# A change to a kernel

A Trainium2 kernel in raw Bass. Each change is traced through the code before it is run; then its result is given, and at the end why.

## The inputs

The reference program's inputs, by name, type and shape:

~~~text
x: float32 [32, 128, 128]
ctx_1024: float32 [32, 128, 128]
L0_xattn_Wq: float32 [128, 128]
L0_xattn_bq: float32 [128]
L0_xattn_Wk: float32 [128, 128]
L0_xattn_bk: float32 [128]
L0_xattn_Wv: float32 [128, 128]
L0_xattn_bv: float32 [128]
L0_xattn_Wo: float32 [128, 128]
L0_xattn_bo: float32 [128]
L0_ffn_conf_w: float32 [8, 128]
L0_ffn_conf_b: float32 [8]
L0_ffn_gate_w: float32 [8, 512, 128]
L0_ffn_up_w: float32 [8, 512, 128]
L0_ffn_down_w: float32 [8, 128, 512]
L0_ffn_wealth: float32 [8]
~~~

## The kernel

This version passes the check below. Parts that the changes do not touch are left out, as marked.

~~~python
from contextlib import ExitStack
import concourse.bass as bass
from concourse import mybir
ALU = mybir.AluOpType
ACT = mybir.ActivationFunctionType
AX_X = mybir.AxisListType.X
F32 = mybir.dt.float32
F16 = mybir.dt.float16
BF16 = mybir.dt.bfloat16
U32 = mybir.dt.uint32
I32 = mybir.dt.int32
P = 128
WSCALE = 64.0
EPS = 1e-5
def attention_moe_kernel(nc, x_tok, ctx_t, qk_pack, vo_pack, w_pack, out_tok):
    L, NB, D = x_tok.shape
    E, _, I3 = w_pack.shape
    I = I3 // 3
    H, HD = 16, D // 16
    UB = 4
    UNITS = NB // UB
    UT = UB * L
    CH = 64
    NCH = UB * L // CH
    RG = 4
    RJ = 2 * RG
    SPAN = L + CH
    IC = I // P
    HC = IC // 2
    TOP = 2
    NT = NB * L
    TB = 2
    TT = TB * P
    REGION = NT + TT
    ROW = D + 2
    BLOCKS = (NT * TOP + E * (P - 1)) // P
    SINGLES = E + 1
    PAIRS = -(-(BLOCKS - SINGLES) // TB)
    TILES = PAIRS + SINGLES
    FULL_UNITS = UNITS - 2
    FULL = (FULL_UNITS * UT * TOP - E * (TT - 1)) // TT
    LATER = TILES - FULL
    LATER_PAIRS = PAIRS - FULL
    SEGS = 2 * E
    FAR = 4.0 * NT
    assert L == P and D == P and E == UNITS and HD == 8 and L == 2 * CH
    with ExitStack() as ctx:
        def sb(name, shape, dt=F32):
            return ctx.enter_context(nc.sbuf_tensor(name, shape, dt))
        def sem(name):
            return ctx.enter_context(nc.semaphore(name))
        ident = sb("ident", [P, P])
        causal = sb("causal", [P, CH])
        headmask = sb("headmask", [P, 4])
        headsel = sb("headsel", [P, RG, 4])
        ones = sb("ones", [P, P])
        minus_half = sb("minus_half", [P, UB])
        minus_one = sb("minus_one", [P, UB])
# ... lines 59 to 77 left out
        rstd1 = sb("rstd1", [P, UB])
# ... lines 79 to 86 left out
        Z = sb("Z", [P, UT])
# ... lines 88 to 108 left out
        before = sb("before", [P, E], BF16)
# ... lines 110 to 134 left out
        blocks_u = sb("blocks_u", [1, E], U32)
        seg_u = sb("seg_u", [1, SEGS], U32)
        seg = sb("seg", [1, SEGS])
        seg_to = sb("seg_to", [1, SEGS])
        seg_base = sb("seg_base", [1, SEGS + 1])
        seg_step = sb("seg_step", [1, SEGS])
        seg_cols = sb("seg_cols", [1, SEGS])
        single_no = sb("single_no", [1, SINGLES])
        single_from = sb("single_from", [1, 1])
        block_at = sb("block_at", [1, LATER])
        passed = sb("passed", [1, LATER, SEGS])
        passed_by = sb("passed_by", [1, LATER, SEGS])
        tile_row = sb("tile_row", [1, LATER])
        tile_col = sb("tile_col", [1, LATER])
        row_at = sb("row_at", [1, TILES], I32)
        cols_at = sb("cols_at", [1, 1 + TILES], I32)
        w_raw = [sb(f"w_raw{i}", [P, 3, I]) for i in range(2)]
        W = 3 * IC * P
        w_hi = sb("w_hi", [P, E * W], F16)
        w_lo = sb("w_lo", [P, E * W], F16)
        METAS = 8
        row_meta = sb("row_meta", [P, METAS, TB, 2])
        row_number = row_meta[:].rearrange("p m s c -> p (m s c)").bitcast(U32).rearrange("p (m s c) -> p m s c", m=METAS, s=TB)
        xgT = sb("xgT", [P, 4, 2, TT], F16)
        silu = sb("silu", [P, 2, HC * TT])
        silu_warm = sb("silu_warm", [P, 1])
        hid = sb("hid", [P, 2, HC * TT])
        hid_hi = sb("hid_hi", [P, 2, 2, HC * TT], F16)
        hid_lo = Kexp[0][:].rearrange("p c j s -> p (c j s)").bitcast(F16)[:, 0:4 * HC * TT].rearrange("p (k q t) -> p k q t", k=2, q=2)
        y_sb = sb("y_sb", [P, 4, TB, P])
        def halves_of(held, n):
            dims = " ".join("abcd"[:len(held.shape) - 1])
            flat = held[:].rearrange(f"p {dims} -> p ({dims})").bitcast(F16)
            return [flat[:, j * 2 * W1:(j + 1) * 2 * W1] for j in range(n)]
        W1 = 3 * I
        single_more = sb("single_more", [P, 2, 2 * W1], F16)
        single_w = (halves_of(w_raw[0], 1) + halves_of(w_raw[1], 1) + halves_of(Pm, 2)
                    + halves_of(Vexp[0], 1) + halves_of(Vexp[1], 1) + halves_of(Kexp[1], 1)
                    + [single_more[:, j, :] for j in range(2)])
        assert len(single_w) == SINGLES
        BACK = UNITS // 2 * UB * TOP * P
        y_back = [w[:, 0:2 * BACK].bitcast(F32).rearrange("p (u b s d) -> p u b s d", u=UNITS // 2, b=UB, s=TOP)
                  for w in (w_hi, w_lo)]
        by_expert = nc.dram_tensor("by_expert", (E * REGION + TT, ROW), F32, kind="Internal").ap()
        by_expert_halves = by_expert.bitcast(F16)
        by_token = nc.dram_tensor("by_token", (NT * TOP, D), F32, kind="Internal").ap()
        low_banks = [ctx.enter_context(nc.psum_tensor(f"bank{i}", [P, 512], F32)) for i in range(2)]
        scores4 = ctx.enter_context(nc.psum_tensor("scores4", [P, RG, 512], F32))
        high_banks = [ctx.enter_context(nc.psum_tensor(f"bank{i}", [P, 512], F32)) for i in range(6, 8)]
        bank = [b[:] for b in low_banks] + [scores4[:, r, :] for r in range(RG)] + [b[:] for b in high_banks]
        score_groups = scores4[:, :, 0:2 * SPAN].rearrange("p r (j t) -> p r j t", j=2)
        qk_loaded = sem("qk_loaded")
        const_loaded = sem("const_loaded")
        const_made = sem("const_made")
        const_dve = sem("const_dve")
        x_loaded = [sem(f"x_loaded{i}") for i in range(2)]
# ... lines 191 to 194 left out
        ve1_done = sem("ve1_done")
        rstd1_done = sem("rstd1_done")
        shift1_done = sem("shift1_done")
        xhat_done = sem("xhat_done")
        xT_ps = sem("xT_ps")
        xT_copied = sem("xT_copied")
# ... lines 201 to 269 left out
        FULL_TABLE = 11
        TABLE = 22
        ROWS_AT = 19
        N_EARLY = 12
        N_MADE = 32
        def units(engine, body):
            for u in range(UNITS):
                body(u, u % 2)
        def tiles(engine, step, ahead=0):
            for i in range(TILES + ahead):
                step(i, i % 4)
        def size(i):
            return 1 if isinstance(i, int) and i >= PAIRS else TB
        def blocks(i):
            return TB * i if not isinstance(i, int) else TB * min(i, PAIRS) + max(0, i - PAIRS)
        def half_slot(i, q):
            return q if size(i) == TB else blocks(i) % 2
        def stored_before(i):
            return 16 * TB * (i // 4) if not isinstance(i, int) else 16 * sum(size(j) for j in range(i % 4, i, 4))
        def meta_free(i):
            return 16 * sum(size(j) for j in range(i % 4, i - METAS + 1, 4))
        def at_least(i, n):
            return not isinstance(i, int) or i >= n
        def before_end(i, n=TILES):
            return not isinstance(i, int) or i < n
        def value_bank(u, half):
            if first(u):
                return bank[7 - half]
            return bank[7] if u == 1 and half == 0 else bank[1 - half]
        def tail_bank(u):
            return bank[4] if last(u) else bank[7]
        def first(u):
            return isinstance(u, int) and u == 0
        def last(u):
            return isinstance(u, int) and u == UNITS - 1
        @block.sync
        def _(sp):
            def load_unit(u, par):
                if not (isinstance(u, int) and u < 2):
                    sp.wait_ge(x_loaded[par], 16 * ((u - par) // 2) if isinstance(u, int) else 16 * (u // 2))
                sp.dma_start(x_all[:, bass.ds(u * UB, UB), :], x_tok[:, bass.ds(u * UB, UB), :]).then_inc(x_loaded[par], 16)
                if not (isinstance(u, int) and u < 2):
                    sp.wait_ge(v_ps, 2 * (u - 1))
                    sp.wait_ge(k_ps, u - 1)
                sp.dma_start(cT[par][:], ctx_t[:, bass.ds(u * NCH, NCH), :]).then_inc(ctx_loaded[par], 16)
            def load_w(u, par):
                if not (isinstance(u, int) and u < 2):
                    sp.wait_ge(wlo_done, 3 * (u - 1))
                sp.dma_start(w_raw[par][:], w_pack[bass.ds(u, 1), :, :].rearrange("o p (m i) -> p (o m) i", m=3)).then_inc(w_loaded[par], 16)
# ... lines 319 to 324 left out
            for u in range(2, UNITS):
                load_unit(u, u % 2)
                load_w(u, u % 2)
            sp.wait_ge(const_made, N_MADE)
            pad_rows = pad_row[:].unsqueeze(1).to_broadcast([P, TB, ROW])
            sp.dma_start(by_expert[E * REGION:E * REGION + TT, :].rearrange("(s p) r -> p s r", s=TB), pad_rows).then_inc(padded, 16)
            def pad():
                sp.wait_ge(pad_at_done, 1)
                for e in range(E):
                    at = sp.value_load(pad_at[0:1, e:e + 1], min_val=e * REGION, max_val=e * REGION + NT)
                    sp.dma_start(by_expert[bass.ds(at, TT), :].rearrange("(s p) r -> p s r", s=TB), pad_rows).then_inc(padded, 16)
# ... lines 336 to 354 left out
            SINGLE_AT = FULL + 1
            def load_single(j):
                if j == 0:
                    sp.wait_ge(table, TABLE)
                    sp.wait_ge(av_done, UB * UNITS)
                col = sp.value_load(cols_at[0:1, 1 + PAIRS + j:2 + PAIRS + j], min_val=0, max_val=(E - 1) * 3 * I)
                held = single_w[j]
                sp.dma_start(held[:, 0:W1], w_hi[:, bass.ds(col, W1)]).then_inc(single_loaded[j], 16)
                sp.dma_start(held[:, W1:2 * W1], w_lo[:, bass.ds(col, W1)]).then_inc(single_loaded[j], 16)
            def load_step(i, k):
                load_tile(i, k)
                for j in range(SINGLES):
                    if i == SINGLE_AT + 3 * j // 2:
                        load_single(j)
            tiles(sp, load_step)
            for k in range(4):
                sp.wait_ge(y_stored[k], 16 * sum(size(i) for i in range(k, TILES, 4)))
            back = by_token.rearrange("(u b t s) d -> u t b s d", u=UNITS, b=UB, s=TOP)
            for u in range(UNITS):
                sp.dma_start(y_back[u % 2][:, u // 2], back[u]).then_inc(y_loaded[u], 16)
            for u in range(UNITS):
                sp.wait_ge(out_done, u + 1)
                sp.dma_start(out_tok[:, bass.ds(u * UB, UB), :], x_all[:, bass.ds(u * UB, UB), :]).then_inc(stored, 16)
            sp.wait_ge(stored, 16 * UNITS)
        @block.gpsimd
        def _(pool):
            n_made = [0]
            def made(ins):
                ins.then_inc(const_made, 1)
                n_made[0] += 1
                pool.wait_ge(const_made, n_made[0])
            def rstd(mv_done, mv, ve, nm, ve_done, rs, rs_done, shift, shift_done, u):
                pool.wait_ge(mv_done, UB * (u + 1))
                pool.tensor_tensor(nm[:], zero[:], mv[:, :, 0], ALU.subtract).then_inc(ve_done, 1)
                pool.tensor_tensor(ve[:], mv[:, :, 1], eps[:], ALU.add).then_inc(ve_done, 1)
                pool.wait_ge(ve_done, 2 * u + 2)
                pool.tensor_tensor(rs[:], ve[:], minus_half[:], ALU.pow).then_inc(rs_done, 1)
                pool.wait_ge(rs_done, u + 1)
                pool.tensor_tensor(shift[:], nm[:], rs[:], ALU.mult).then_inc(shift_done, 1)
            def front(u):
                rstd(mv1_done, mv1, ve1, nm1, ve1_done, rstd1, rstd1_done, shift1, shift1_done, u)
            def tail(u):
                rstd(mv2_done, mv2, ve2, nm2, ve2_done, rstd2, rstd2_done, shift2, shift2_done, u)
            def tail_weights(u, par):
                pool.wait_ge(vexp_act, u + 1)
                pool.tensor_tensor(vsum[:], vexp[:], ones[:, 0:UB], ALU.add).then_inc(vsum_done, 1)
                pool.wait_ge(vsum_done, u + 1)
                pool.tensor_tensor(wts[:], vsum[:], minus_one[:], ALU.pow).then_inc(wts_done, 1)
                pool.wait_ge(wts_done, u + 1)
                if u >= 2:
                    pool.wait_ge(dispatched[par], 16 * UB * TOP * (u // 2))
                pool.tensor_tensor(token_rows[par][:, :, 0, D], wts[:], per_scale[:], ALU.mult).then_inc(weights_done, 1)
                pool.wait_ge(weights_done, TOP * u + 1)
                pool.tensor_tensor(token_rows[par][:, :, 1, D], token_rows[par][:, :, 0, D], vexp[:], ALU.mult).then_inc(weights_done, 1)
            def tail_rows(u, par):
                pool.wait_ge(row_hi_done, u + 1)
                for s in range(TOP):
                    pool.tensor_tensor(row_halves[par][:, :, s, D:2 * D], x2hat[par][:], row_halves[par][:, :, s, 0:D], ALU.subtract).then_inc(row_lo_done, 1)
                if not first(u):
                    pool.wait_ge(id_next, u)
                pool.tensor_tensor(row_ids[par][:, :, :, D + 1], pair_id[:], unit_start[:], ALU.add).then_inc(row_id_done, 1)
            def dispatch(u, batches):
                if 0 in batches:
                    pool.wait_ge(row_lo_done, TOP * (u + 1))
                    pool.wait_ge(weights_done, TOP * (u + 1))
                    pool.wait_ge(rows_to_done, u + 1)
                    pool.wait_ge(row_id_done, u + 1)
                    pool.tensor_tensor(unit_start[:], unit_start[:], unit_ids[:], ALU.add).then_inc(id_next, 1)
                for b in batches:
                    for s in range(TOP):
                        pool.indirect_dma_start(by_expert, bass.IndirectOffsetOnAxis(ap=rows_to[u % 2][:, s, b:b + 1], axis=0),
                                                token_rows[u % 2][:, b, s, :], None).then_inc(dispatched[u % 2], 16)
            def body(u, par):
                if not last(u):
                    front(u + 1)
                else:
                    dispatch(u - 2, range(UB - 1))
                if not first(u):
                    tail(u - 1)
                if u >= 2 and not last(u):
                    dispatch(u - 2, range(UB - 1))
                if u >= 2:
                    dispatch(u - 2, range(UB - 1, UB))
                if not first(u):
                    tail_weights(u - 1, 1 - par)
                    tail_rows(u - 1, 1 - par)
            made(pool.memset(ones[:], 1.0))
            made(pool.affine_select(ident[:], ones[:], [[1, P]], ALU.is_equal, 0.0, base=0, channel_multiplier=-1))
            made(pool.memset(minus_half[:], -0.5))
            made(pool.memset(eps[:], EPS))
            made(pool.memset(minus_one[:], -1.0))
            made(pool.memset(per_scale[:], 1.0 / WSCALE))
            made(pool.memset(zero[:], 0.0))
            made(pool.memset(causal[:], 1.0))
            for half in range(2):
                rows = slice(half * CH, half * CH + CH)
                made(pool.affine_select(causal[rows, :], causal[rows, :], [[1, CH]], ALU.is_ge, 0.0, base=0, channel_multiplier=-1))
            ones_h = ones[:, 0:H].rearrange("p (r j) -> p r j", r=RG)
            made(pool.affine_select(headsel[:], ones_h, [[-4 * HD, RG], [-HD, 4]], ALU.is_ge, 0.0, base=0, channel_multiplier=1))
            made(pool.affine_select(headsel[:], headsel[:], [[4 * HD, RG], [HD, 4]], ALU.is_ge, 0.0, base=HD - 1, channel_multiplier=-1))
            front(0)
            made(pool.iota(iota8[:], [[1, E]], base=0, channel_multiplier=0, allow_small_or_imprecise_dtypes=True))
            made(pool.memset(ones_b[:], 1.0))
            made(pool.affine_select(earlier[:], ones_b[:], [[1, P]], ALU.is_gt, 0.0, base=0, channel_multiplier=-1))
            made(pool.iota(region[:], [[REGION, E]], base=0, channel_multiplier=0, allow_small_or_imprecise_dtypes=True))
            made(pool.iota(pair_id[:], [[TOP * L, UB], [1, TOP]], base=0, channel_multiplier=TOP))
            made(pool.iota(full_no[:], [[TB, FULL]], base=0, channel_multiplier=0, allow_small_or_imprecise_dtypes=True))
            made(pool.memset(taken_to[:], 0.0))
            made(pool.iota(block_at[:, 0:LATER_PAIRS], [[TB, LATER_PAIRS]], base=0, channel_multiplier=0, allow_small_or_imprecise_dtypes=True))
            made(pool.iota(single_no[:], [[1, SINGLES]], base=0, channel_multiplier=0, allow_small_or_imprecise_dtypes=True))
            made(pool.iota(seg_base[:, 0:E], [[REGION, E]], base=0, channel_multiplier=0, allow_small_or_imprecise_dtypes=True))
            made(pool.memset(seg_base[:, SEGS:SEGS + 1], float(E * REGION)))
            made(pool.memset(seg_cols[:], float(3 * I)))
            made(pool.memset(seg_cols[:, E - 1:E], float(-(E - 1) * 3 * I)))
            made(pool.memset(cols_at[:, 0:1], 0))
            made(pool.memset(before[:], 0.0))
            made(pool.memset(unit_ids[:], TOP * UT))
            made(pool.memset(unit_start[:], 0))
            made(pool.memset(pad_row[:], 0.0))
            made(pool.memset(pad_row[:, D + 1:D + 2], FAR))
            made(pool.tensor_copy(pad_row[:, D + 1:D + 2].bitcast(U32), pad_row[:, D + 1:D + 2]))
            units(pool, body)
            dispatch(UNITS - 2, range(UB - 1))
            tail(UNITS - 1)
            dispatch(UNITS - 2, range(UB - 1, UB))
            def tile_step(i, k):
                pool.wait_ge(y_done, blocks(i + 1))
                for s in range(size(i)):
                    pool.indirect_dma_start(by_token, bass.IndirectOffsetOnAxis(ap=row_number[:, i % METAS, s, 1:2], axis=0),
                                            y_sb[:, k, s, :], None, bounds_check=NT * TOP - 1,
                                            oob_is_err=False).then_inc(y_stored[k], 16)
                if i == 3:
                    tail_rows(UNITS - 1, (UNITS - 1) % 2)
                if i == 4:
                    tail_weights(UNITS - 1, (UNITS - 1) % 2)
                if 5 <= i < 5 + UB:
                    dispatch(UNITS - 1, [i - 5])
            tiles(pool, tile_step)
        @block.scalar
        def _(act):
            def weights(u, par, m):
                act.wait_ge(w_loaded[par], 16 * (u // 2) + 16)
                act.activation(w_hi[:, bass.ds(u * (3 * I) + m * I, I)], w_raw[par][:, m, :], ACT.Copy, scale=WSCALE).then_inc(whi_done, 1)
            def norm(dst, u, rs, shift, done):
                for b in range(UB):
                    act.activation(dst[:, b, :], x_all[:, bass.ds(u * UB + b, 1), :].rearrange("p o d -> p (o d)"),
                                   ACT.Identity, bias=shift[:, b:b + 1], scale=rs[:, b:b + 1]).then_inc(done, 1)
            def front_norm(u):
                act.wait_ge(shift1_done, u + 1)
                if not first(u):
                    act.wait_ge(xT_ps, u)
                norm(xhat, u, rstd1, shift1, xhat_done)
            def tail_norm(u, par):
                act.wait_ge(shift2_done, u + 1)
                if u >= 2:
                    act.wait_ge(row_lo_done, TOP * (u - 1))
                norm(x2hat[par], u, rstd2, shift2, x2hat_done)
            def front_copy_x(u):
                act.wait_ge(xT_ps, u + 1)
                act.activation(xT[:], bank[0][:], ACT.Copy).then_inc(xT_copied, 1)
            def front_neg(u, m):
                ps, ready, bneg = ((bank[1], k_ps, bk_neg), (bank[0], q_ps, bq_neg))[m]
                act.wait_ge(ready, u + 1)
                act.activation(expn[:, m, :], ps[:], ACT.Relu, bias=bneg[:], scale=-1.0).then_inc(neg_done, 1)
            def front_exp(u, m):
                act.wait_ge(neg_done, 2 * u + m + 1)
                act.activation(expn[:, m, :], expn[:, m, :], ACT.Exp, scale=-1.0).then_inc(exp_done, 1)
            def front_keys(u, par, js):
                act.wait_ge(qk_done, 2 * u + 1)
                if not (isinstance(u, int) and u < 2):
                    act.wait_ge(scores_ps, UB * (u - 1))
                for j in js:
                    act.activation(Kexp[par][:, :, j, :], kT[:].rearrange("p (c s) -> p c s", s=CH), ACT.Copy,
                                   scale=headmask[:, j:j + 1]).then_inc(kexp_done, 1)
            def off_scores(u, b):
                act.wait_ge(scores_ps, UB * u + b + 1)
                if b >= 2 or not first(u):
                    act.wait_ge(av_done, UB * u + b - 1)
                act.activation(Pm[:, b % 2, :, CH:L].rearrange("p (r j) t -> p r j t", r=RG),
                               score_groups[:, :, :, CH:L], ACT.Copy).then_inc(off_done, 1)
            def tail_x2(u, par):
                act.wait_ge(x2T_ps, u + 1)
                act.activation(x2T[:], tail_bank(u), ACT.Copy).then_inc(x2T_copied, 1)
            def tail_rows(u, par):
                act.wait_ge(x2hat_done, UB * (u + 1))
                if u >= 2:
                    act.wait_ge(dispatched[par], 16 * UB * TOP * (u // 2))
                act.activation(row_halves[par][:, :, :, 0:D], x2hat[par][:].unsqueeze(2).to_broadcast([P, UB, TOP, D]), ACT.Copy).then_inc(row_hi_done, 1)
            def tail_exp1(u):
                act.wait_ge(lg_ps, u + 1)
                act.activation(conf_e[:], tail_bank(u)[:, 0:UB * E].rearrange("p (b e) -> p b e", b=UB), ACT.Exp, scale=-1.0).then_inc(lg_exp, 1)
            def tail_exp2(u):
                act.wait_ge(vdiff_done, u + 1)
                if not first(u):
                    act.wait_ge(weights_done, TOP * u)
                act.activation(vexp[:], vdiff[:], ACT.Exp).then_inc(vexp_act, 1)
            def body(u, par):
                off_scores(u, 0)
                for m in range(3):
                    weights(u, par, m)
                if not last(u):
                    front_neg(u + 1, 0)
                    front_exp(u + 1, 0)
                    front_norm(u + 1)
                off_scores(u, 1)
                if not last(u):
                    front_keys(u + 1, 1 - par, range(2))
                    front_copy_x(u + 1)
                if not first(u):
                    tail_norm(u - 1, 1 - par)
                if not last(u):
                    front_neg(u + 1, 1)
                    front_exp(u + 1, 1)
                off_scores(u, 2)
                if not first(u):
                    tail_x2(u - 1, 1 - par)
                if not last(u):
                    front_keys(u + 1, 1 - par, range(2, 4))
                if not first(u):
                    tail_exp1(u - 1)
                off_scores(u, 3)
                if not first(u):
                    tail_exp2(u - 1)
                    tail_rows(u - 1, 1 - par)
            act.wait_ge(const_dve, 5)
            front_neg(0, 0)
            front_norm(0)
            front_exp(0, 0)
            front_copy_x(0)
            front_keys(0, 0, range(2))
            front_neg(0, 1)
            front_exp(0, 1)
            units(act, body)
            def results(i, kk):
                act.wait_ge(y_ps, i + 1)
                act.wait_ge(meta_loaded[i % METAS], 16 * (i // METAS) + 16)
                if at_least(i, 4):
                    act.wait_ge(y_stored[kk], stored_before(i))
                for s in range(size(i)):
                    act.activation(y_sb[:, kk, s, :], bank[6 + kk % 2][:, s * P:(s + 1) * P], ACT.Copy,
                                   scale=row_meta[:, i % METAS, s, 0:1]).then_inc(y_done, 1)
            def silu_of(i, q):
                step = blocks(i) + q
                act.wait_ge(gate_ps, step + 1)
                if at_least(i, 1):
                    act.wait_ge(hid_done, step - 1)
                slot = half_slot(i, q)
                act.activation(silu[:, slot, :], bank[slot], ACT.Silu, scale=1.0 / WSCALE).then_inc(silu_done, 1)
            def high(i, k, q):
                act.wait_ge(hid_done, blocks(i) + q + 1)
                if at_least(i, 2):
                    act.wait_ge(y_ps, i - 1)
                slot = half_slot(i, q)
                act.activation(hid_hi[:, k % 2, slot, :], hid[:, slot, :], ACT.Copy).then_inc(hi_done, 1)
            def tile_step(i, k):
                if before_end(i):
                    silu_of(i, 0)
                    if size(i) == TB:
                        silu_of(i, 1)
# ... lines 614 to 624 left out
                if i == 3:
                    tail_rows(UNITS - 1, (UNITS - 1) % 2)
                if i == 4:
                    tail_exp2(UNITS - 1)
# ... lines 629 to 631 left out
        def _(dve):
            def stats(u, st, st_done):
                for b in range(UB):
                    dve.bn_stats(st[:, b, :], x_all[:, bass.ds(u * UB + b, 1), :].rearrange("p o d -> p (o d)")).then_inc(st_done, 1)
            def aggregate(mv, st, mv_done):
                for b in range(UB):
                    dve.bn_aggr(mv[:, b, :], st[:, b, :]).then_inc(mv_done, 1)
            def carry(i):
                dve.memset(carrier[:, i:i + 1], 0.0)
            def front_stats(u, par):
                dve.wait_ge(x_loaded[par], 16 * (u // 2) + 16)
                carry(0)
                stats(u, stats1, stats1_done)
            def front_aggregate(u):
                dve.wait_ge(stats1_done, UB * (u + 1))
                carry(1)
                aggregate(mv1, stats1, mv1_done)
            def tail_stats(u):
                dve.wait_ge(x1_done, u + 1)
                carry(2)
                stats(u, stats2, stats2_done)
            def tail_aggregate(u):
                dve.wait_ge(stats2_done, UB * (u + 1))
                carry(3)
                aggregate(mv2, stats2, mv2_done)
            def elu_k(u, par):
                dve.wait_ge(exp_done, 2 * u + 1)
                dve.scalar_tensor_tensor(kT[:], bank[1][:], bk_one[:], expn[:, 0, :], ALU.add, ALU.max).then_inc(qk_done, 1)
            def elu_q(u, par):
                dve.wait_ge(exp_done, 2 * u + 2)
                dve.scalar_tensor_tensor(qT[par][:], bank[0][:], bq_one[:], expn[:, 1, :], ALU.add, ALU.max).then_inc(qk_done, 1)
            def front_v(u, par):
                for half in range(2):
                    dve.wait_ge(v_ps, 2 * u + half + 1)
                    for a in range(2):
                        rows = slice(a * CH, a * CH + CH)
                        cs = slice(half * NCH // 2, (half + 1) * NCH // 2)
                        src = value_bank(u, half)[rows, :].rearrange("p (c g a k) -> p c g a k", g=RJ, a=2, k=HD)[:, :, :, a, :]
                        dst = Vexp[par][rows, cs, :, a * HD:(a + 1) * HD]
                        bvv = bv_b[rows, :].rearrange("p (g a k) -> p g a k", g=RJ, a=2)[:, :, a, :]
                        dve.tensor_tensor(dst, src, bvv.unsqueeze(1).to_broadcast([CH, NCH // 2, RJ, HD]), ALU.add).then_inc(vexp_done, 1)
            def front_z(u, par):
                if not first(u):
                    dve.wait_ge(o_done, u)
                for b in range(UB):
                    cols = slice(b * L, (b + 1) * L)
                    dve.tensor_tensor_scan(Z[:, cols], ones[:], qT[par][:, cols], 0.0, ALU.mult, ALU.add).then_inc(z_done, 1)
                dve.wait_ge(z_done, UB * (u + 1))
                dve.reciprocal(Z[:], Z[:]).then_inc(rz_done, 1)
            def mask_scores(u, b):
                dve.wait_ge(off_done, UB * u + b + 1)
                if b >= 2 or not first(u):
                    dve.wait_ge(av_done, UB * u + b - 1)
                for at in (0, L):
                    dve.tensor_tensor(Pm[:, b % 2, :, at:at + CH].rearrange("p (r j) t -> p r j t", r=RG),
                                      score_groups[:, :, :, at:at + CH],
                                      causal[:].unsqueeze(1).unsqueeze(1).to_broadcast([P, RG, 2, CH]), ALU.mult).then_inc(diag_done, 1)
            def tail_o(u, par):
                dve.wait_ge(av_done, UB * (u + 1))
                dve.wait_ge(rz_done, u + 1)
                dve.tensor_tensor(oT[:], bank[6][:], Z[:], ALU.mult).then_inc(o_done, 1)
            def tail_x1(u):
                dve.wait_ge(ao_ps, u + 1)
                xu = x_all[:, bass.ds(u * UB, UB), :]
                dve.tensor_tensor(xu, tail_bank(u).rearrange("p (b d) -> p b d", b=UB), xu, ALU.add).then_inc(x1_done, 1)
            ROUTER = 10
            def tail_bids(u):
                step = [ROUTER * u]
                def done(ins, wait=True):
                    ins.then_inc(router, 1)
                    step[0] = step[0] + 1
                    if wait:
                        dve.wait_ge(router, step[0])
# ... lines 705 to 713 left out
            def tail_choose(u):
                step = [ROUTER * u + 3]
                def done(ins, wait=True):
                    ins.then_inc(router, 1)
                    step[0] = step[0] + 1
                    if wait:
                        dve.wait_ge(router, step[0])
# ... lines 721 to 739 left out
            def weights(u, par, m):
                dve.wait_ge(whi_done, 3 * u + m + 1)
                cols = bass.ds(u * (3 * I) + m * I, I)
                dve.scalar_tensor_tensor(w_lo[:, cols], w_raw[par][:, m, :], WSCALE, w_hi[:, cols], ALU.mult, ALU.subtract).then_inc(wlo_done, 1)
            n_full = [0]
            def full_entry(ins):
                ins.then_inc(full_table, 1)
                n_full[0] += 1
                dve.wait_ge(full_table, n_full[0])
            row_bits = P.bit_length() - 1
            def full_segments():
                dve.wait_ge(full_ps, 1)
                full_entry(dve.tensor_copy(full_u[:], bank[0][0:1, 0:E]))
                full_entry(dve.tensor_scalar(full_u[:], full_u[:], row_bits + 1, 1, ALU.logical_shift_right, ALU.logical_shift_left))
                full_entry(dve.tensor_copy(full[:], full_u[:]))
                full_entry(dve.tensor_tensor_scan(full_to[:], ones[0:1, 0:E], full[:], 0.0, ALU.mult, ALU.add))
                full_entry(dve.tensor_scalar(full_step[:], full[:], float(-P), float(REGION), ALU.mult, ALU.add))
            def full_tiles():
# ... lines 758 to 766 left out
            def entry(ins):
                ins.then_inc(table, 1)
                n_table[0] += 1
                dve.wait_ge(table, n_table[0])
            def each(of_seg):
                return of_seg[:].unsqueeze(1).to_broadcast([1, LATER, SEGS])
            def table_taken():
                entry(dve.tensor_scalar(taken_to[:, 1:1 + E], full_to[:], float(TB * FULL), None, ALU.min))
                entry(dve.tensor_tensor(taken[:], taken_to[:, 1:1 + E], taken_to[:, 0:E], ALU.subtract))
                entry(dve.scalar_tensor_tensor(seg_base[:, 0:E], taken[:], float(P), seg_base[:, 0:E], ALU.mult, ALU.add))
            def table_segments():
                dve.wait_ge(count_ps, 1)
                entry(dve.tensor_scalar(blocks_u[:], tail_bank(UNITS - 1)[0:1, 96:96 + E], float(P - 1), None, ALU.add))
                dve.tensor_tensor(pad_at[:], tail_bank(UNITS - 1)[0:1, 96:96 + E], region[0:1, :], ALU.add).then_inc(pad_at_done, 1)
                entry(dve.tensor_scalar(seg_u[:, 0:E], blocks_u[:], row_bits + 1, 1, ALU.logical_shift_right, ALU.logical_shift_left))
                entry(dve.tensor_scalar(seg_u[:, E:SEGS], blocks_u[:], row_bits, 1, ALU.logical_shift_right, ALU.bitwise_and))
                entry(dve.tensor_copy(seg[:], seg_u[:]))
                entry(dve.tensor_tensor(seg[:, 0:E], seg[:, 0:E], taken[:], ALU.subtract))
            def table_steps():
                entry(dve.tensor_tensor_scan(seg_to[:], ones[0:1, 0:SEGS], seg[:], 0.0, ALU.mult, ALU.add))
                entry(dve.scalar_tensor_tensor(seg_base[:, E:SEGS], seg[:, 0:E], float(P), seg_base[:, 0:E], ALU.mult, ALU.add))
                entry(dve.tensor_tensor(seg_step[:], seg_base[:, 1:SEGS + 1], seg_base[:, 0:SEGS], ALU.subtract))
                entry(dve.scalar_tensor_tensor(seg_step[:], seg[:], float(-P), seg_step[:], ALU.mult, ALU.add))
                entry(dve.tensor_scalar(single_from[:], seg_to[:, E - 1:E], float(TB * LATER_PAIRS), None, ALU.min))
                entry(dve.tensor_tensor(block_at[:, LATER_PAIRS:LATER], single_no[:], single_from[:].to_broadcast([1, SINGLES]), ALU.add))
            def table_rows():
                entry(dve.tensor_tensor(passed[:], block_at[:].unsqueeze(2).to_broadcast([1, LATER, SEGS]), each(seg_to), ALU.is_ge))
                entry(dve.tensor_tensor(passed_by[:], passed[:], each(seg_step), ALU.mult))
                entry(dve.tensor_reduce(tile_row[:], passed_by[:], AX_X, ALU.add))
                entry(dve.scalar_tensor_tensor(tile_row[:], block_at[:], float(P), tile_row[:], ALU.mult, ALU.add))
            def table_columns():
                entry(dve.tensor_scalar(row_at[:, FULL:TILES], tile_row[:], seg_base[:, 0:1], float(E * REGION), ALU.add, ALU.min))
                assert n_table[0] == ROWS_AT, n_table[0]
                entry(dve.tensor_tensor(passed_by[:], passed[:], each(seg_cols), ALU.mult))
                entry(dve.tensor_reduce(tile_col[:], passed_by[:], AX_X, ALU.add))
                entry(dve.tensor_scalar(cols_at[:, 1 + FULL:1 + TILES], tile_col[:], float((E - 1) * 3 * I), None, ALU.min))
                assert n_table[0] == TABLE, n_table[0]
            def body(u, par):
                if not first(u):
                    tail_o(u - 1, 1 - par)
                if last(u):
                    full_segments()
                if first(u):
                    mask_scores(u, 0)
                elif not last(u):
                    front_stats(u + 1, 1 - par)
                    front_aggregate(u + 1)
                if not last(u):
                    front_v(u + 1, 1 - par)
                if not first(u):
                    mask_scores(u, 0)
                if last(u):
                    full_tiles()
                if not first(u):
                    tail_x1(u - 1)
                    tail_stats(u - 1)
                    tail_aggregate(u - 1)
                if not last(u):
                    elu_k(u + 1, 1 - par)
                mask_scores(u, 1)
                front_z(u, par)
                mask_scores(u, 2)
                if not last(u):
                    elu_q(u + 1, 1 - par)
                for m in range(3):
                    weights(u, par, m)
                if not first(u):
                    tail_bids(u - 1)
                    tail_choose(u - 1)
                mask_scores(u, 3)
                if not first(u):
                    tail_place(u - 1)
            def first_keys(js):
                dve.wait_ge(qk_done, 1)
                for j in js:
                    dve.tensor_scalar(Kexp[0][:, :, j, :], kT[:].rearrange("p (c s) -> p c s", s=CH), headmask[:, j:j + 1], None,
                                      ALU.mult).then_inc(kexp_done, 1)
            dve.memset(Vexp[0][:], 0.0)
            front_stats(0, 0)
            front_aggregate(0)
            dve.wait_ge(qk_loaded, 16)
            for b_c, b_n, b_1 in ((bk_c, bk_neg, bk_one), (bq_c, bq_neg, bq_one)):
                dve.tensor_scalar(b_n[:], b_c, -1.0, None, ALU.mult).then_inc(const_dve, 1)
                dve.tensor_scalar(b_1[:], b_c, 1.0, None, ALU.add).then_inc(const_dve, 1)
            dve.wait_ge(const_made, N_EARLY)
            dve.tensor_reduce(headmask[:], headsel[:].rearrange("p r j -> p j r"), AX_X, ALU.add).then_inc(const_dve, 1)
            dve.memset(Vexp[1][:], 0.0)
            dve.wait_ge(const_dve, 5)
            elu_k(0, 0)
            first_keys(range(2, 4))
            front_stats(1, 1)
            front_aggregate(1)
            elu_q(0, 0)
            dve.wait_ge(const_loaded, 16)
            front_v(0, 0)
            dve.wait_ge(const_made, N_MADE)
            units(dve, body)
            tail_o(UNITS - 1, (UNITS - 1) % 2)
            def hidden(i, k, q):
                step, slot = blocks(i) + q, half_slot(i, q)
                dve.wait_ge(silu_done, step + 1)
                dve.wait_ge(up_ps, step + 1)
                if at_least(i, 1):
                    dve.wait_ge(lo_done, step - 1)
                dve.scalar_tensor_tensor(hid[:, slot, :], bank[2 + slot], 1.0 / WSCALE, silu[:, slot, :],
                                         ALU.mult, ALU.mult).then_inc(hid_done, 1)
            def low(i, k, q):
                slot = half_slot(i, q)
                dve.wait_ge(hi_done, blocks(i) + q + 1)
                dve.tensor_tensor(hid_lo[:, k % 2, slot, :], hid[:, slot, :], hid_hi[:, k % 2, slot, :], ALU.subtract).then_inc(lo_done, 1)
            def tile_step(i, k):
                hidden(i, k, 0)
                if size(i) == TB:
                    hidden(i, k, 1)
                if i == 0:
                    tail_x1(UNITS - 1)
                for q in range(size(i)):
                    low(i, k, q)
                    if i == 4 and q == 0:
# ... lines 886 to 911 left out
        def _(pe):
            def front_transpose_x(u):
                pe.wait_ge(xhat_done, UB * (u + 1))
                if not first(u):
                    pe.wait_ge(vexp_done, 4 * u + 4)
                for b in range(UB):
                    ins = pe.transpose(bank[0][:, b * L:(b + 1) * L], xhat[:, b, :], ident[:])
                ins.then_inc(xT_ps, 1)
            def front_project_k(u, par):
                if u < 2:
                    pe.wait_ge(ctx_loaded[par], 16)
                else:
                    pe.wait_ge(vexp_done, 4 * u + 2)
                pe.matmul(bank[1], Wk_s, cT[par][:], start=True, stop=True).then_inc(k_ps, 1)
            def front_project_q(u):
                pe.wait_ge(xT_copied, u + 1)
                pe.matmul(bank[0], Wq_s, xT[:], start=True, stop=True).then_inc(q_ps, 1)
            def front_values(u, par, half):
                pe.wait_ge(ctx_loaded[par], 16 * (u // 2) + 16)
                if u == 1 and half == 0:
                    pe.wait_ge(vexp_done, 2)
                elif not first(u):
                    pe.wait_ge(qk_done, 2 * u - 1 + half)
                for c in range(half * NCH // 2, (half + 1) * NCH // 2):
                    ps = value_bank(u, half)[:, (c % 4) * P:(c % 4 + 1) * P]
                    for a in range(2):
                        ins = pe.matmul(ps[a * CH:(a + 1) * CH, :], cT[par][:, c, :], Wv_s, start=True, stop=True)
                ins.then_inc(v_ps, 1)
            def scores(u, par, b):
                if b == 0:
                    pe.wait_ge(kexp_done, 4 * (u + 1))
                    pe.wait_ge(qk_done, 2 * (u + 1))
                if b >= 1 or not first(u):
                    pe.wait_ge(diag_done, 2 * (UB * u + b))
                for j in range(2):
                    for h in range(2):
                        c = 2 * b + h
                        at, n = (0, L) if h == 0 else (L, CH)
                        for r in range(RG):
                            rows = slice(32 * r, 32 * r + 32)
                            ins = pe.matmul(scores4[:, r, j * SPAN + at:j * SPAN + at + n], Kexp[par][rows, c, 2 * j:2 * j + 2, :],
                                            qT[par][rows, c * CH:c * CH + n], start=(j == 0 and h == 0), stop=True, skip_group_check=True)
                ins.then_inc(scores_ps, 1)
            def values(u, par, b):
                if b == 0:
                    pe.wait_ge(vexp_done, 4 * (u + 1))
                    if not first(u):
                        pe.wait_ge(o_done, u)
                pe.wait_ge(diag_done, 2 * (UB * u + b + 1))
                for h in range(2):
                    c = 2 * b + h
                    at, n = (0, L) if h == 0 else (L, CH)
                    for j in range(2):
                        for r in range(RG):
                            ins = pe.matmul(bank[6][32 * r:32 * r + 32, c * CH:c * CH + n], Vexp[par][:, c, 2 * r:2 * r + 2, :].rearrange("p g k -> p (g k)")[:, 16 * j:16 * j + 32],
                                            Pm[:, b % 2, 2 * r + j, at:at + n],
                                            start=(b == 0 and h == 0 and j == 0), stop=(h == 1 and j == 1), skip_group_check=True)
                ins.then_inc(av_done, 1)
            def full_count():
                pe.wait_ge(before_done, FULL_UNITS)
                pe.matmul(bank[0][:, 0:E], ones_b[:], before[:], start=True, stop=True).then_inc(full_ps, 1)
            def tail_out(u):
                if not first(u):
                    pe.wait_ge(rows_to_done, u)
                pe.matmul(tail_bank(u).rearrange("p (b d) -> p b d", b=UB), ones[0:1, :], bo_b[0:1, :].unsqueeze(1).to_broadcast([1, UB, P]),
                          start=True, stop=False, skip_group_check=True)
                pe.wait_ge(o_done, u + 1)
                for b in range(UB):
                    ins = pe.matmul(tail_bank(u)[:, b * P:(b + 1) * P], oT[:, b * L:(b + 1) * L], Wo_s, start=False, stop=True, skip_group_check=True)
                ins.then_inc(ao_ps, 1)
            def tail_x2(u, par):
                pe.wait_ge(x2hat_done, UB * (u + 1))
                for b in range(UB):
                    ins = pe.transpose(tail_bank(u)[:, b * L:(b + 1) * L], x2hat[par][:, b, :], ident[:])
                ins.then_inc(x2T_ps, 1)
            def tail_logits(u):
                pe.wait_ge(x2T_copied, u + 1)
                pe.matmul(tail_bank(u)[:, 0:UB * E].rearrange("p (b e) -> p b e", b=UB), ones[0:1, :], cb_b[0:1, :].unsqueeze(1).to_broadcast([1, UB, E]),
                          start=True, stop=False, skip_group_check=True)
                for b in range(UB):
                    ins = pe.matmul(tail_bank(u)[:, b * E:(b + 1) * E], x2T[:, b * L:(b + 1) * L], confT, start=False, stop=True, skip_group_check=True)
                ins.then_inc(lg_ps, 1)
            def tail_rank(u):
# ... lines 995 to 997 left out
                ps = tail_bank(u)[:, 64:64 + UB * E]
                pe.matmul(ps, earlier[:], chosen[:].rearrange("p b e -> p (b e)"), start=True, stop=False, skip_group_check=True)
                for b in range(UB - 1):
                    pe.matmul(ps[:, (b + 1) * E:].rearrange("p (n e) -> p n e", e=E), ones_b[:],
                              chosen[:, b:b + 1, :].to_broadcast([P, UB - 1 - b, E]), start=False, stop=False, skip_group_check=True)
                pe.matmul(ps.rearrange("p (b e) -> p b e", b=UB), ones_b[:], before[:].unsqueeze(1).to_broadcast([P, UB, E]),
                          start=False, stop=True, skip_group_check=True).then_inc(rank_ps, 1)
            def body(u, par):
                if last(u):
                    full_count()
                if not first(u):
                    tail_out(u - 1)
                if not last(u):
                    front_project_k(u + 1, 1 - par)
                if first(u):
                    front_values(1, 1, 0)
                    front_values(1, 1, 1)
                scores(u, par, 1)
                values(u, par, 0)
                if not last(u):
                    front_transpose_x(u + 1)
                    front_project_q(u + 1)
                scores(u, par, 2)
                if not first(u):
                    tail_x2(u - 1, 1 - par)
                values(u, par, 1)
                if u < UNITS - 2:
                    front_values(u + 2, par, 0)
                if not first(u):
                    tail_logits(u - 1)
                scores(u, par, 3)
                values(u, par, 2)
                if not first(u):
                    tail_rank(u - 1)
                if u < UNITS - 2:
                    front_values(u + 2, par, 1)
                values(u, par, 3)
                if not last(u):
                    scores(u + 1, 1 - par, 0)
            pe.wait_ge(qk_loaded, 16)
            front_project_k(0, 0)
            pe.wait_ge(const_loaded, 16)
            front_values(0, 0, 0)
            pe.wait_ge(const_made, 2)
            front_transpose_x(0)
            front_project_q(0)
            front_values(0, 0, 1)
            scores(0, 0, 0)
            pe.wait_ge(const_dve, 5)
            pe.wait_ge(const_made, N_MADE)
            units(pe, body)
            def all_count():
                pe.wait_ge(before_done, UNITS)
                pe.matmul(tail_bank(UNITS - 1)[:, 96:96 + E], ones_b[:], before[:], start=True, stop=True).then_inc(count_ps, 1)
            def weights_of(i, col, at):
                if i < PAIRS:
                    return w_hi[:, bass.ds(col + at, P)], w_lo[:, bass.ds(col + at, P)]
                held = single_w[i - PAIRS]
                return held[:, at:at + P], held[:, W1 + at:W1 + at + P]
            def gate_up(i, k, col):
                if i >= PAIRS:
                    pe.wait_ge(single_loaded[i - PAIRS], 32)
                pe.wait_ge(xgT_loaded[k], 16 * (i // 4) + 16)
                n = size(i) * P
                per = IC // size(i)
                x_hi, x_lo = xgT[:, k, 0, 0:n], xgT[:, k, 1, 0:n]
                for q in range(size(i)):
                    slot = half_slot(i, q)
                    if at_least(i, 1):
                        pe.wait_ge(hid_done, blocks(i) + q - 1)
                    for m, ready in ((0, gate_ps), (1, up_ps)):
                        for c in range(per):
                            ps = bank[2 * m + slot][:, c * n:(c + 1) * n]
                            high, low = weights_of(i, col, m * I + (q * per + c) * P)
                            pe.matmul(ps, high, x_hi, start=(c == 0), stop=False, skip_group_check=True)
                            pe.matmul(ps, high, x_lo, start=False, stop=False, skip_group_check=True)
                            ins = pe.matmul(ps, low, x_hi, start=False, stop=True, skip_group_check=True)
                        ins.then_inc(ready, 1)
            def down(i, k, col):
# ... lines 1077 to 1083 left out
                for c in range(IC):
                    high, low = weights_of(i, col, 2 * I + c * P)
                    slot = half_slot(i, c // per)
                    for s in range(size(i)):
                        ps = bank[6 + k % 2][:, s * P:(s + 1) * P]
                        h = slice((c % per) * n + s * P, (c % per) * n + (s + 1) * P)
                        pe.matmul(ps, hid_hi[:, k % 2, slot, h], high, start=(c == 0 and s == 0), stop=False, skip_group_check=True)
                        pe.matmul(ps, hid_hi[:, k % 2, slot, h], low, start=False, stop=False, skip_group_check=True)
                        ins = pe.matmul(ps, hid_lo[:, k % 2, slot, h], high, start=False, stop=(c == IC - 1), skip_group_check=True)
                ins.then_inc(y_ps, 1)
            def load_cols(i, n):
                _, cols = nc.values_load_multi_w_load_instructions(
                    cols_at[0:1, bass.ds(i, n + 1)], engines=(mybir.EngineType.PE,), min_val=0, max_val=(E - 1) * 3 * I,
                    skip_runtime_bounds_check_because="the table holds min(column, (E - 1) * 3 * I)")
                return cols
# ... lines 1099 to 1116 left out
            def single_step(i, col):
                gate_up(i, i % 4, None)
                down(i - 1, (i - 1) % 4, col)
            TURN = 8
# ... lines 1121 to 1131 left out
def kernel(**inputs):
# ... lines 1133 to 1139 left out
    def rows(name):
        return _np.broadcast_to(g[name][None, :], (width, g[name].shape[0]))
    down = g["L0_ffn_down_w"]
    experts, _, inner = down.shape
# ... lines 1144 to 1154 left out
    for name, a in layout.items():
        a = _np.ascontiguousarray(a)
        arrays[f"in_{name}_dram"] = a
        args.append(nc.dram_tensor(f"in_{name}_dram", a.shape, _mybir.dt.from_np(a.dtype), kind="ExternalInput").ap())
    args.append(nc.dram_tensor("out_dram", (length, n, width), _mybir.dt.float32, kind="ExternalOutput").ap())
# ... lines 1160 to 1163 left out
~~~

## The check

Each version is built for the chip and then run in the instruction-level simulator with its race detector on. The run must end, and the outputs must be finite and agree with the reference within bounds. A version can fail by a data race, a semaphore race, a deadlock, NaN or inf, wrong values, a read of memory that it has not written, or a refusal by the build. The simulator fills memory that was never written with NaN and refuses most reads of bytes that still belong to an earlier tile.

## Change 1, to the kernel above

~~~diff
--- before.py
+++ after.py
@@ -158,6 +158,7 @@
         xgT = sb("xgT", [P, 4, 2, TT], F16)
         silu = sb("silu", [P, 2, HC * TT])
         silu_warm = sb("silu_warm", [P, 1])
+        exp_warm = sb("exp_warm", [P, 1])
         hid = sb("hid", [P, 2, HC * TT])
         hid_hi = sb("hid_hi", [P, 2, 2, HC * TT], F16)
         hid_lo = Kexp[0][:].rearrange("p c j s -> p (c j s)").bitcast(F16)[:, 0:4 * HC * TT].rearrange("p (k q t) -> p k q t", k=2, q=2)
@@ -392,6 +393,8 @@
                 pool.wait_ge(rs_done, u + 1)
                 pool.tensor_tensor(shift[:], nm[:], rs[:], ALU.mult).then_inc(shift_done, 1)
             def front(u):
+                if u == 1:
+                    pool.wait_ge(xhat_done, UB)
                 rstd(mv1_done, mv1, ve1, nm1, ve1_done, rstd1, rstd1_done, shift1, shift1_done, u)
             def tail(u):
                 rstd(mv2_done, mv2, ve2, nm2, ve2_done, rstd2, rstd2_done, shift2, shift2_done, u)
@@ -427,7 +430,9 @@
             def body(u, par):
                 if not last(u):
                     front(u + 1)
-                else:
+                if u >= 2:
+                    tail_rows(u - 2, par)
+                if last(u):
                     dispatch(u - 2, range(UB - 1))
                 if not first(u):
                     tail(u - 1)
@@ -437,7 +442,6 @@
                     dispatch(u - 2, range(UB - 1, UB))
                 if not first(u):
                     tail_weights(u - 1, 1 - par)
-                    tail_rows(u - 1, 1 - par)
             made(pool.memset(ones[:], 1.0))
             made(pool.affine_select(ident[:], ones[:], [[1, P]], ALU.is_equal, 0.0, base=0, channel_multiplier=-1))
             made(pool.memset(minus_half[:], -0.5))
@@ -474,6 +478,7 @@
             made(pool.memset(pad_row[:, D + 1:D + 2], FAR))
             made(pool.tensor_copy(pad_row[:, D + 1:D + 2].bitcast(U32), pad_row[:, D + 1:D + 2]))
             units(pool, body)
+            tail_rows(UNITS - 2, (UNITS - 2) % 2)
             dispatch(UNITS - 2, range(UB - 1))
             tail(UNITS - 1)
             dispatch(UNITS - 2, range(UB - 1, UB))
@@ -483,7 +488,7 @@
                     pool.indirect_dma_start(by_token, bass.IndirectOffsetOnAxis(ap=row_number[:, i % METAS, s, 1:2], axis=0),
                                             y_sb[:, k, s, :], None, bounds_check=NT * TOP - 1,
                                             oob_is_err=False).then_inc(y_stored[k], 16)
-                if i == 3:
+                if i == 2:
                     tail_rows(UNITS - 1, (UNITS - 1) % 2)
                 if i == 4:
                     tail_weights(UNITS - 1, (UNITS - 1) % 2)
@@ -576,14 +581,16 @@
                 if not first(u):
                     tail_exp2(u - 1)
                     tail_rows(u - 1, 1 - par)
+            act.wait_ge(const_made, 1)
+            act.activation(exp_warm[:], ones[:, 0:1], ACT.Exp)
+            front_norm(0)
             act.wait_ge(const_dve, 5)
             front_neg(0, 0)
-            front_norm(0)
+            front_copy_x(0)
             front_exp(0, 0)
-            front_copy_x(0)
-            front_keys(0, 0, range(2))
             front_neg(0, 1)
             front_exp(0, 1)
+            front_keys(0, 0, range(1))
             units(act, body)
             def results(i, kk):
                 act.wait_ge(y_ps, i + 1)
@@ -852,10 +859,11 @@
             dve.tensor_reduce(headmask[:], headsel[:].rearrange("p r j -> p j r"), AX_X, ALU.add).then_inc(const_dve, 1)
             dve.memset(Vexp[1][:], 0.0)
             dve.wait_ge(const_dve, 5)
-            elu_k(0, 0)
-            first_keys(range(2, 4))
+            dve.wait_ge(shift1_done, 1)
             front_stats(1, 1)
             front_aggregate(1)
+            elu_k(0, 0)
+            first_keys(range(1, 4))
             elu_q(0, 0)
             dve.wait_ge(const_loaded, 16)
             front_v(0, 0)
@@ -1034,11 +1042,13 @@
                 values(u, par, 3)
                 if not last(u):
                     scores(u + 1, 1 - par, 0)
+            pe.wait_ge(const_made, 2)
+            for _ in range(8):
+                pe.matmul(bank[5][:, 0:P], ident[:], ident[:], start=True, stop=True)
             pe.wait_ge(qk_loaded, 16)
             front_project_k(0, 0)
             pe.wait_ge(const_loaded, 16)
             front_values(0, 0, 0)
-            pe.wait_ge(const_made, 2)
             front_transpose_x(0)
             front_project_q(0)
             front_values(0, 0, 1)
~~~

### Trace

1. Hunks in diff order.
 - New SBUF tensor `exp_warm` [P, 1].
 - Pool `front(1)` gains a wait `xhat_done >= UB`.
 - Pool `body(u)`: `tail_rows(u - 2, par)` now follows `front`, and `tail_rows(u - 1, 1 - par)` leaves the end. The last-unit `dispatch` sits under `if last(u)`.
 - After `units`, `tail_rows(6, 0)` is added. In the tile loop, `tail_rows(7, 1)` moves from i == 3 to i == 2.
 - Scalar prologue: warm Exp from `ones`, then `front_norm(0)`, the `const_dve` wait, neg 0, copy_x, exp 0, neg 1, exp 1, and keys for j = 0 only.
 - Vector prologue: wait `shift1_done >= 1`, stats and aggregate of unit 1, `elu_k(0, 0)`, keys 1..3, `elu_q`.
 - PE prologue: `const_made >= 2` moves to the front, with eight matmuls into `bank[5][:, 0:P]`.

2. `exp_warm`: one fp32 per partition, written by ScalarE and read by nobody. Its source is `made(pool.memset(ones[:], 1.0))`, the first increment, and the wait is `const_made >= 1`. Pool waits after every `made`, so value 1 can only mean the memset finished. SBUF grows by 4 bytes of payload.

3. Scalar prologue. Can `front_norm(0)` run before its data exist? It waits `shift1_done >= 1`. Pool gives that after `rstd`, which waits `mv1_done >= 4`, which follows DVE statistics gated by `x_loaded[0] >= 16`. So x, rstd1 and shift1 are complete. `front_neg(0, 0)` needs `bk_neg`, covered by `const_dve >= 5`. `front_copy_x(0)` waits `xT_ps >= 1`; `front_exp(0, 0)` waits `neg_done >= 1`; `front_neg(0, 1)` waits `q_ps`, which PE gives only after `xT_copied`. Bank[0] is therefore written, copied, rewritten and read in sequence.

4. rstd1 and shift1 reuse. Formerly DVE reached unit 1's statistics only after `exp_done >= 1`, behind the norm on ScalarE. With `elu_k` later, could Pool `front(1)` overwrite `rs` and `shift` while norm(0) reads them? Pool now waits `xhat_done >= 4`, and each of the four norm activations increments it once on completion. Norm(1) needs `shift1_done >= 2`, which comes after, so only norm(0) can supply those four. The overwrite is ordered.

5. mv1 and stats1 reuse. DVE aggregate(1) writes mv1, which Pool's two tensor_tensors of `front(0)` read. `dve.wait_ge(shift1_done, 1)` precedes it. The shift reads nm1 and rs, and Pool waited `ve_done >= 2` for both mv1 readers before that. The same chain had `mv1_done >= 4`, so aggregate(0) has finished with stats1 before stats(1) writes it. Both reuses are closed by the new wait.

6. Keys. `kexp_done` for unit 0 receives DVE 3 (j = 1, 2, 3) plus ScalarE 1 (j = 0), total 4, as `scores(0, 0, 0)` demands. Columns j are disjoint. ScalarE waits `qk_done >= 1` for kT and already has headmask through `const_dve >= 5`; DVE has the same two waits. Could keys of unit 1 fill the count early? ScalarE `body(0)` starts with `off_scores(0, 0)`, needing `scores_ps >= 1`, hence after the count of 4. kT is next written by `elu_k(1)` at `exp_done >= 3`, which lies behind ScalarE's j = 0 key on that FIFO engine. The expn half for K is rewritten only after `scores_ps >= 1`, which needs `qk_done >= 2`.

7. Prologue cycle? DVE waits `const_made >= 12`. Counting Pool: seven through `zero`, `causal` 8, its two halves 10, headsel 11 and 12, then `front(0)`. Pool then needs only `mv1_done >= 4`, already given. DVE next needs `x_loaded[1] >= 16`; `load_unit(1)` has no wait for u < 2, though its call is in omitted lines. `elu_k(0)` needs exp 0, which needs `k_ps`, norm(0), the transpose and `const_loaded`; none needs DVE beyond `const_dve`. `elu_q` needs exp 1, whose q projection needs xT only. In `body(0)`, Pool's `xhat_done` wait is met by the prologue. No cycle appears.

8. PE warm-up. `const_made >= 2` covers `ident`. Bank[5] is `scores4[:, 3, :]`; the output is 128 fp32, inside one bank. The next writer is scores row tile r = 3. Does a row-tile overlap with the full-array matmul arise? The Trainium skill (TensorE page) says matmuls start and complete in program order. Moreover `scores(0, 0, 0)` waits `qk_done >= 2`, whose chain includes `k_ps` from a matmul after the warm-ups, so they are finished. Stale written-bits are cleared by `start=(j == 0 and h == 0)`, the first write there; the Trainium skill's PSUM page says this clears the whole bank over the quadrants written. Nobody reads the warm-up values. The transpose still has ident by the earlier wait.

9. Pool rows, first trips. Body(0) and body(1): no rows. Body(2): `front(3)`, `tail_rows(0)` waits `row_hi_done >= 1` (ScalarE body(1)), writes lo and ids; `dispatch(0)` waits `row_lo_done >= 2`, `row_id_done >= 1`, then moves unit_start and gives `id_next` 1. Body(3): `tail_rows(1)` waits `id_next >= 1`. Each id is computed from the right start.

10. Does the one-trip delay starve ScalarE? In body(u), `tail_norm(u - 1)` waits `row_lo_done >= 2(u - 2)`, meaning rows of u - 3; Pool did those in body(u - 1). For u = 5 the value is 6, rows 0..2, and Pool body(4) did rows 2. ScalarE `tail_rows(u - 1)` waits for dispatch of u - 3, also issued in Pool body(u - 1). Pool's `tail_rows(u - 2)` waits on ScalarE body(u - 1), whose `tail_exp2(u - 2)` needs only weights through u - 3 and DVE's choice. `tail_weights(u - 1)` waits dispatch of u - 3, likewise issued. Overwrites of token rows remain behind `dispatched` through `row_hi_done`.

11. Last trips. Body(7): rows(5), dispatch(5, 0..2), tail(6), dispatch(5, 3), weights(6). Then rows(6) waits `row_hi_done >= 7`, from ScalarE body(7), which needs tail(6), already passed. `id_next` is 6 there and 7 after dispatch(6). Every unit's rows occur once; `row_lo_done` ends at 16.

12. Tile loop: Pool at i == 2 now waits `row_hi_done >= 8`, given by ScalarE at i == 3. Is there a loop? Pool has issued stores of tiles 0, 1, 2 by then. ScalarE's rows(7) wait `dispatched[1] >= 16 * 8 * 3`, units 1, 3, 5, all issued, and `x2hat_done >= 32`, resting on tail(7), before the tile loop. The printed `results` waits `y_stored` only from tile 4, where 32 on slot 0 is tile 0's two stores. `meta_free` reaches back 8 tiles, and FULL = (6144 - 2040) / 256 = 16, so early tiles do not need unit 7. Parts of ScalarE `tile_step` and `load_tile` are left out; nothing printed needs a later Pool step. Weights(7) stay at i == 4 and dispatch starts at i == 5, after rows(7).

13. Weighing: no printed fault stands. The riskiest new access is Pool's unit 1 rewrite of rstd1 and shift1, closed by `pool.wait_ge(xhat_done, UB)`, with its partner mv1 closed by `dve.wait_ge(shift1_done, 1)`. The remaining doubt is the earlier Pool wait at tile 2 against omitted lines. The forecast is a pass.

Verdict before the run: it passes the check (chance of passing: 88 in 100).

### Result

The version passed the check. It also gave the right result on a Trainium2 chip.

## Why change 1 passed

A near version failed with a data race:

~~~text
RaceCondition: Single-core race (core 0)
WRITE(rstd1) without proper synchronization with prior op READ(rstd1) which is Activation instruction #2, but this WRITE is only synchronized with Activation instructions through #0.
Prior Instruction I-2093 : ACT Activation wait:S[shift1_done]>=1 out=[dt.float32@xhat_set:[[512, 128], [1, 128]]] in=[dt.float32@x_all_set:[[4096, 128], [1, 128]], dt.float32@shift1_set:[[4, 128], [1, 1]], dt.float32@rstd1_set:[[4, 128], [1, 1]], 0] func=ActivationFunctionType.Identity  update:S[xhat_done]++1
[cut]
~~~

From that version to this one:

~~~diff
--- before.py
+++ after.py
@@ -394,4 +394,6 @@
                 pool.tensor_tensor(shift[:], nm[:], rs[:], ALU.mult).then_inc(shift_done, 1)
             def front(u):
+                if u == 1:
+                    pool.wait_ge(xhat_done, UB)
                 rstd(mv1_done, mv1, ve1, nm1, ve1_done, rstd1, rstd1_done, shift1, shift1_done, u)
             def tail(u):
~~~

The easiest break is the reuse of `rstd1` and `shift1`. Before the change, DVE ran `elu_k(0, 0)` before `front_stats(1, 1)`. Its wait `exp_done >= 1` stood behind `front_exp(0, 0)`, which ScalarE issued after `front_norm(0)` on its FIFO queue, so Pool's `front(1)` could not get `mv1_done >= 8` before the norms had run. After the change, the only wait in front of DVE's unit 1 statistics that depends on unit 0's norm chain is `shift1_done >= 1`. That wait protects `mv1` and `stats1`, but says nothing about ScalarE.

The line that keeps it right is `pool.wait_ge(xhat_done, UB)` under `if u == 1`: four norm activations each add one, and unit 1's norm needs `shift1_done >= 2`, so the value 4 means all readers of unit 0 finished.

The near version differs by exactly this wait. Its message names a WRITE of `rstd1` unordered with an Activation that reads `rstd1_set` under `shift1_done >= 1` and updates `xhat_done`: a norm activation of unit 0. The writer's instruction is not printed; by the code it is likely Pool's `pool.tensor_tensor(rs[:], ve[:], minus_half[:], ALU.pow)` of `front(1)`. The deciding rule, that a rewrite needs an ordering with the earlier reader's completion, comes from the message. The near version on a chip is not run.

The trace in hindsight. The forecast was right. Step 4 decided it: it named the lost ordering through `exp_done >= 1` and the wait for four `xhat_done` increments that replaces it. Step 5 rightly gave `mv1` and `stats1` to the other new wait. The recounts hold: 12 early Pool increments, 3 + 1 key increments, 384 for `dispatched[1]`, FULL = 4104 // 256 = 16. Step 7 rested on the left-out call of `load_unit(1)`, and step 12 on left-out parts of `load_tile` and ScalarE's `tile_step`; the passing simulator run and the correct chip result settle those doubts about a hang in this version.

To carry over. When a prologue reorder starts the next unit's statistics earlier, list every single buffer that the next unit rewrites (among them `mv1`, `stats1`, `ve1`, `nm1`, `rstd1`, `shift1`) and find, for each, a wait that follows the completion of its last reader, on whichever engine that is (for `stats1` it is DVE itself). A wait covering one buffer need not cover the next.
